# A change to a kernel

A Trainium2 kernel in raw Bass. Each change is traced through the code before it is run; then its result is given, and at the end why.

## The inputs

From the reference program:

~~~python
kernel_name = 'mk_adj_preln_d2_adj_r2_b6896c'
_drawn_inputs = setup_inputs
def setup_inputs(seed: int=0):
    np.random.seed(seed)
    _w = jnp.asarray
    def _rec_inputs():
        import jax
        import jax.numpy as jnp
        _gk = jax.random.key(seed)
        x = -0.000929 + 1 * jax.random.normal(jax.random.fold_in(_gk, 1), (4096, 128), jnp.float32)
        _a = jax.random.bernoulli(jax.random.fold_in(_gk, 2), 0.000976562, (4096, 4096))
        _af = _a.astype(jnp.float32)
        adj = _af
        return (x, adj)
    x, adj = _rec_inputs()
    def _L0_gnn_setup():
        import jax, jax.numpy as jnp
        import numpy as np
        N, IN_DIM, OUT_DIM, HEADS = (2048, 128, 128, 4)
        D_K = OUT_DIM // HEADS
        NEG_SLOPE = 0.2
        key = jax.random.key(seed)
        k1, k2, k3, k4, k5 = jax.random.split(key, 5)
        H = jax.random.normal(k1, (N, IN_DIM), dtype=jnp.float32)
        A = jax.random.randint(k2, (N, N), 0, 2).astype(jnp.float32)
        W = jax.random.normal(k3, (OUT_DIM, IN_DIM), dtype=jnp.float32) * (1.0 / np.sqrt(IN_DIM))
        a_l = jax.random.normal(k4, (HEADS, D_K), dtype=jnp.float32) * 0.1
        a_r = jax.random.normal(k5, (HEADS, D_K), dtype=jnp.float32) * 0.1
        return {'H': H, 'A': A, 'W': W, 'a_l': a_l, 'a_r': a_r}
    _L0_gnn_all = _L0_gnn_setup()
    _L0_gnn_in = {k: v for k, v in _L0_gnn_all.items() if k in ('W', 'a_l', 'a_r')}
    del _L0_gnn_all
    def _L1_gnn_setup():
        import jax, jax.numpy as jnp
        import numpy as np
        N, IN_FEAT, OUT_FEAT, H = (2048, 128, 128, 8)
        D = OUT_FEAT // H
        ADJ_DENSITY = 0.05
        key = jax.random.key(seed)
        kx, kw, kb, ka, kadj = jax.random.split(key, 5)
        x = jax.random.normal(kx, (N, IN_FEAT), dtype=jnp.float32)
        W = jax.random.normal(kw, (OUT_FEAT, IN_FEAT), dtype=jnp.float32) * (1.0 / np.sqrt(IN_FEAT))
        b = jax.random.normal(kb, (OUT_FEAT,), dtype=jnp.float32) * 0.01
        a = jax.random.normal(ka, (H, 2 * D), dtype=jnp.float32)
        adj_matrix = jax.random.bernoulli(kadj, ADJ_DENSITY, (N, N)).astype(jnp.float32)
        return {'x': x, 'W': W, 'b': b, 'a': a, 'adj_matrix': adj_matrix}
    _L1_gnn_all = _L1_gnn_setup()
    _L1_gnn_in = {k: v for k, v in _L1_gnn_all.items() if k in ('W', 'b', 'a')}
    del _L1_gnn_all
    return {'x': x, 'adj': adj, 'L0_gnn_W': _L0_gnn_in['W'], 'L0_gnn_a_l': _L0_gnn_in['a_l'], 'L0_gnn_a_r': _L0_gnn_in['a_r'], 'L1_gnn_W': _L1_gnn_in['W'], 'L1_gnn_b': _L1_gnn_in['b'], 'L1_gnn_a': _L1_gnn_in['a']}
def setup_inputs(seed=0):
    import zlib
    import numpy as np
    out = dict(_drawn_inputs(seed))
    spreads = {}
    factors = {'L0_gnn_a_l': 3.053, 'L1_gnn_b': 6.495}
    for name, (base, spread) in spreads.items():
        noise = np.random.default_rng([zlib.crc32(name.encode()), seed]).standard_normal(out[name].shape)
        drawn = base * np.exp(spread * noise) if base else spread * noise
        out[name] = jnp.asarray(drawn.astype(out[name].dtype))
    for name, factor in factors.items():
        out[name] = (out[name] * factor).astype(out[name].dtype)
    return out
~~~

## The kernel

This version passes the check below. Parts that the changes do not touch are left out, as marked.

~~~python
from contextlib import ExitStack
import concourse.bass as bass
from concourse import mybir
F32 = mybir.dt.float32
U32 = mybir.dt.uint32
I32 = mybir.dt.int32
BF16 = mybir.dt.bfloat16
ALU = mybir.AluOpType
ACT = mybir.ActivationFunctionType
AX_X = mybir.AxisListType.X
P = 128
N = 4096
D = 128
T = N // P
H0, H1 = 4, 8
D0, D1 = D // H0, D // H1
S0, S1 = D + 4 * H0, D + 4 * H1
SM = S1
SLOPE = 0.2
EPS = 1e-5
BIG = 1e30
# ... lines 22 to 27 stand in the diff
    m = Memory()
    def sb(name, shape, dt=F32):
        return ctx.enter_context(nc.sbuf_tensor(name, shape, dt))
    m.ident = sb("ident", [P, P])
    m.ones = sb("ones", [P, P])
    m.head0 = sb("head0", [P, H0])
    m.head1 = sb("head1", [P, H1])
    m.w_in = sb("w_in", [P, 2, D])
    m.a_in = sb("a_in", [P, 5])
    m.spread0 = sb("spread0", [P, 4 * H0])
    m.spread1 = sb("spread1", [P, 4 * H1])
    m.weights0 = sb("weights0", [P, S0])
    m.weights1 = sb("weights1", [P, S1])
    m.bias_row = sb("bias_row", [1, S1])
    m.eps = sb("eps", [P, 1])
    m.x_sb = sb("x_sb", [P, T, D])
    m.table = sb("table", [P, T, SM])
    m.stats = sb("stats", [P, T, 6])
    m.mean_var = sb("mean_var", [P, T, 2])
# ... lines 47 to 53 stand in the diff
        return ctx.enter_context(nc.semaphore(name))
    w_loaded, shapes, folded, on_pe, evacuated = (
        sem("w_loaded"), sem("shapes"), sem("folded"), sem("on_pe"), sem("evacuated"))
    with nc.Block() as block:
        @block.sync
        def _(sp):
            sp.dma_start(m.w_in[:, 0, :], W0[:, :]).then_inc(w_loaded, 16)
            sp.dma_start(m.w_in[:, 1, :], W1[:, :]).then_inc(w_loaded, 16)
            sp.dma_start(m.a_in[:, 0:1], ar.rearrange("h (d o) -> (h d) o", o=1)).then_inc(w_loaded, 16)
            sp.dma_start(m.a_in[:, 1:2], al.rearrange("h (d o) -> (h d) o", o=1)).then_inc(w_loaded, 16)
            sp.dma_start(m.a_in[:, 4:5], b1.rearrange("(d o) -> d o", o=1)).then_inc(w_loaded, 16)
            for half, col in ((1, 2), (0, 3)):
                for h in range(H1):
                    sp.dma_start(m.a_in[h * D1:(h + 1) * D1, col:col + 1],
                                 a1[h, half * D1:(half + 1) * D1].rearrange("(d o) -> d o", o=1)).then_inc(w_loaded, 16)
        @block.gpsimd
        def _(pool):
            pool.memset(m.ident[:, :], 0.0).then_inc(shapes, 1)
            pool.memset(m.ones[:, :], 1.0).then_inc(shapes, 1)
            pool.memset(m.head0[:, :], 1.0).then_inc(shapes, 1)
            pool.memset(m.head1[:, :], 1.0).then_inc(shapes, 1)
            pool.memset(m.eps[:, :], EPS).then_inc(shapes, 1)
            pool.wait_ge(shapes, 5)
            pool.affine_select(out=m.ident[:, :], in_=m.ident[:, :], compare_op=ALU.not_equal, fill=1.0,
                               base=0, pattern=[[-1, P]], channel_multiplier=1).then_inc(shapes, 1)
            for mask, heads, d in ((m.head0, H0, D0), (m.head1, H1, D1)):
                pool.affine_select(out=mask[:, :], in_=mask[:, :], compare_op=ALU.is_ge, fill=0.0,
                                   base=0, pattern=[[-d, heads]], channel_multiplier=1).then_inc(shapes, 1)
            pool.wait_ge(shapes, 8)
            for mask, heads, d in ((m.head0, H0, D0), (m.head1, H1, D1)):
                pool.affine_select(out=mask[:, :], in_=mask[:, :], compare_op=ALU.is_ge, fill=0.0,
                                   base=d - 1, pattern=[[d, heads]], channel_multiplier=-1).then_inc(shapes, 1)
        @block.vector
        def _(dve):
            dve.wait_ge(w_loaded, (5 + 2 * H1) * 16)
            dve.wait_ge(shapes, 10)
            for k in range(2):
                dve.tensor_scalar(m.spread0[:, 2 * k * H0:(2 * k + 1) * H0], m.head0[:, :], m.a_in[:, k:k + 1], None,
                                  ALU.mult).then_inc(folded, 1)
                dve.tensor_scalar(m.spread1[:, 2 * k * H1:(2 * k + 1) * H1], m.head1[:, :], m.a_in[:, 2 + k:3 + k],
                                  None, ALU.mult).then_inc(folded, 1)
            dve.wait_ge(folded, 4)
            for k in range(2):
                for sp_, h in ((m.spread0, H0), (m.spread1, H1)):
                    dve.tensor_scalar(sp_[:, (2 * k + 1) * h:(2 * k + 2) * h], sp_[:, 2 * k * h:(2 * k + 1) * h],
                                      SLOPE, None, ALU.mult).then_inc(folded, 1)
# ... lines 100 to 108 left out
        def _(pe):
            pe.wait_ge(w_loaded, (5 + 2 * H1) * 16)
            pe.wait_ge(shapes, 10)
            pe.transpose(m.psum[0][:, 0:D], m.w_in[:, 0, :], m.ident[:, :]).then_inc(on_pe, 1)
            pe.transpose(m.psum[1][:, 0:D], m.w_in[:, 1, :], m.ident[:, :]).then_inc(on_pe, 1)
            pe.wait_ge(folded, 8)
            pe.matmul(m.psum[2][:, 0:4 * H0], m.w_in[:, 0, :], m.spread0[:, :], start=True, stop=True).then_inc(on_pe, 1)
            pe.matmul(m.psum[3][:, 0:4 * H1], m.w_in[:, 1, :], m.spread1[:, :], start=True, stop=True).then_inc(on_pe, 1)
            pe.matmul(m.psum[4][0:1, 0:D], m.a_in[:, 4:5], m.ident[:, :], start=True, stop=True).then_inc(on_pe, 1)
            pe.matmul(m.psum[5][0:1, 0:4 * H1], m.a_in[:, 4:5], m.spread1[:, :], start=True, stop=True).then_inc(on_pe, 1)
def load_x(nc, ctx, m, x, tag):
    x_loaded = ctx.enter_context(nc.semaphore("x_loaded" + tag))
    with nc.Block() as block:
        @block.sync
        def _(sp):
            sp.dma_start(m.x_sb[:, :, :], x.rearrange("(t p) d -> p t d", p=P)).then_inc(x_loaded, 16)
            sp.wait_ge(x_loaded, 16)
def transform(nc, ctx, m, layer, tag):
    weights, cols = (m.weights0, S0) if layer == 0 else (m.weights1, S1)
    def sem(name):
        return ctx.enter_context(nc.semaphore(name + tag))
    stats_done, var_done, root_done, rstd_done, norm_done, turned, relu_done, product_done, stored = (
# ... lines 131 to 193 left out
def attend_any(nc, ctx, m, layer, adj, g, tag):
    heads, dh = (H0, D0) if layer == 0 else (H1, D1)
    def sem(name):
        return ctx.enter_context(nc.semaphore(name + tag))
    diag_done, spread_done, row_done, a_loaded, chain, shifted, exp_done, turned, turn_copied, summed, normed = (
        sem("diag_done"), sem("spread_done"), sem("row_done"), sem("a_loaded"), sem("chain"), sem("shifted"),
        sem("exp_done"), sem("turned"), sem("turn_copied"), sem("summed"), sem("normed"))
    STEPS = 7 if layer == 0 else 5
    with nc.Block() as block:
        @block.sync
        def _(sp):
            sp.dma_start(g.adj[:, :], adj[0:P, :]).then_inc(a_loaded, 16)
            with sp.Fori(1, heads * T) as k:
                sp.wait_ge(shifted, k)
                sp.dma_start(g.adj[:, :], adj[bass.ds((k % T) * P, P), :]).then_inc(a_loaded, 16)
# ... lines 209 to 220 left out
                    def step(ins):
                        ins.then_inc(chain, 1)
                        at[0] += 1
                        dve.wait_ge(chain, k * STEPS + at[0])
# ... lines 225 to 254 left out
        def _(act):
            with act.Fori(0, heads) as h:
                for c in range(NCH):
                    act.wait_ge(spread_done, h * NCH + c + 1)
                    act.activation(g.row[:, c * CHUNK:(c + 1) * CHUNK], m.psum[2][:, :], ACT.Copy).then_inc(row_done, 1)
                with act.Fori(0, T) as i:
                    k = h * T + i
                    act.wait_ge(shifted, k + 1)
                    act.activation(g.e[:, :], g.e[:, :], ACT.Exp, bias=g.top[:, 1:2],
                                   accum_out=g.top[:, 2:3]).then_inc(exp_done, 1)
        @block.tensor
        def _(pe):
            with pe.Fori(0, heads) as h:
                for c in range(NCH):
                    pe.wait_ge(diag_done, h * NCH + c + 1)
                    if c:
                        pe.wait_ge(row_done, h * NCH + c)
                    pe.matmul(m.psum[2][:, :], m.ones[:, :], g.diag[:, :, :], start=True, stop=True).then_inc(spread_done, 1)
                with pe.Fori(0, T) as i:
                    k = h * T + i
                    def turn(c):
                        if c >= 2:
                            pe.wait_ge(turn_copied, k * NCH + c - 1)
                        for b in range(BPC):
                            last = pe.transpose(m.psum[c % 2][:, b * P:(b + 1) * P],
                                                g.e[:, c * CHUNK + b * P:c * CHUNK + (b + 1) * P], m.ident[:, :])
                        last.then_inc(turned, 1)
                    pe.wait_ge(exp_done, k + 1)
                    turn(0)
                    for c in range(NCH):
                        if c + 1 < NCH:
                            turn(c + 1)
                        pe.wait_ge(turn_copied, k * NCH + c + 1)
                        for b in range(BPC):
                            blk = c * BPC + b
                            last = pe.matmul(m.psum[3][:, 0:dh], g.p_t[:, c % 2, b * P:(b + 1) * P],
                                             m.table[:, blk, bass.ds(h * dh, dh)], start=blk == 0, stop=blk == T - 1)
                        last.then_inc(summed, 1)
def finish_any(nc, ctx, m, layer, out, g, tag):
    def sem(name):
        return ctx.enter_context(nc.semaphore(name + tag))
    low, exp_done, high, added, written = sem("low"), sem("exp_done"), sem("high"), sem("added"), sem("written")
    flat = g.att[:, :, :].rearrange("p t d -> p (t d)")
    x_flat = m.x_sb[:, :, :].rearrange("p t d -> p (t d)")
    with nc.Block() as block:
        @block.vector
        def _(dve):
            if layer == 0:
                dve.tensor_scalar(g.e[:, :], flat, 0.0, None, ALU.min).then_inc(low, 1)
                dve.tensor_scalar(flat, flat, 0.0, -1.0, ALU.max, ALU.add).then_inc(high, 1)
                dve.wait_ge(high, 1)
                dve.wait_ge(exp_done, 1)
                dve.tensor_tensor(flat, flat, g.e[:, :], ALU.add).then_inc(high, 1)
                dve.wait_ge(high, 2)
            dve.tensor_tensor(x_flat, x_flat, flat, ALU.add).then_inc(added, 1)
        @block.scalar
        def _(act):
            if layer == 0:
                act.wait_ge(low, 1)
                act.activation(g.e[:, :], g.e[:, :], ACT.Exp).then_inc(exp_done, 1)
        @block.sync
        def _(sp):
            if layer == 1:
# ... lines 318 to 331 stand in the diff
    load_x(nc, ctx, m, x, "_any")
    for layer in range(2):
        transform(nc, ctx, m, layer, f"_nodes{layer}")
        attend_any(nc, ctx, m, layer, adj, g, f"_any{layer}")
        finish_any(nc, ctx, m, layer, out, g, f"_end{layer}")
def build(nc, x, adj, W0, al, ar, W1, b1, a1, out):
# ... lines 338 to 344 stand in the diff
    import numpy as _np
    import concourse.bacc as _bacc
    from concourse import mybir as _mybir
    from concourse.bass_utils import run_bass_kernel_spmd as _run
    nc = _bacc.Bacc("TRN2", target_bir_lowering=False, num_devices=1)
    arrays, args = {}, []
    for name in _INS:
        a = _np.ascontiguousarray(inputs[name])
        arrays[f"in_{name}_dram"] = a
        args.append(nc.dram_tensor(f"in_{name}_dram", a.shape, _mybir.dt.from_np(a.dtype), kind="ExternalInput").ap())
    for i, (shape, dtype) in enumerate(_OUTS):
        dt = _mybir.dt.from_np(_np.dtype(dtype))
        args.append(nc.dram_tensor(f"out_{i}_dram", shape, dt, kind="ExternalOutput").ap())
    build(nc, *args)
    r = _run(nc, [arrays], core_ids=[0])
    return r.results[0]["out_0_dram"]
~~~

## The check

Each version is built for the chip and then run in the instruction-level simulator with its race detector on. The run must end, and the outputs must be finite and agree with the reference within bounds. A version can fail by a data race, a semaphore race, a deadlock, NaN or inf, wrong values, a read of memory that it has not written, or a refusal by the build. The simulator fills memory that was never written with NaN and refuses most reads of bytes that still belong to an earlier tile.

## Change 1, to the kernel above

~~~diff
--- before.py
+++ after.py
@@ -22,6 +22,17 @@
 CHUNK = 512
 NCH = N // CHUNK
 BPC = CHUNK // P
+SEG = 1024
+NSEG = N // SEG
+FOUND = 8
+CAND = NSEG * FOUND
+K = 16
+EC = 5
+E = EC * P
+G0, G1 = D + 2 * H0, D + 2 * H1
+V0, V1 = D + H0, D + H1
+HIT = float(N)
+DEN_MAX = 1e30
 class Memory:
     pass
 def allocate(nc, ctx):
@@ -47,7 +58,8 @@
     m.rstd = sb("rstd", [P, T])
     m.normed = sb("normed", [P, 2, D])
     m.h_t = sb("h_t", [P, 2, P])
-    m.psum = [ctx.enter_context(nc.psum_tensor(f"bank{b}", [P, CHUNK], F32)) for b in range(8)]
+    m.psum_all = ctx.enter_context(nc.psum_tensor("psum_all", [P, 8 * CHUNK], F32))
+    m.psum = [m.psum_all[:, b * CHUNK:(b + 1) * CHUNK] for b in range(8)]
     return m
 def prepare(nc, ctx, m, W0, al, ar, W1, b1, a1):
     def sem(name):
@@ -318,14 +330,581 @@
                 sp.wait_ge(added, 1)
                 sp.dma_start(out.rearrange("(t p) d -> p t d", p=P), m.x_sb[:, :, :]).then_inc(written, 16)
                 sp.wait_ge(written, 16)
-def any_path(nc, ctx, m, x, adj, out):
+def allocate_sparse(nc, ctx):
+    f = Memory()
+    def sb(name, shape, dt=F32):
+        return ctx.enter_context(nc.sbuf_tensor(name, shape, dt))
+    f.adj = sb("adj_rows", [P, 3, N])
+    f.sign = sb("sign", [P, 2, N], BF16)
+    f.hit = sb("hit", [P, P], BF16)
+    f.ones_b = sb("ones_b", [64, P], BF16)
+    f.column = sb("column", [64, N], BF16)
+    f.before = sb("before", [P, P])
+    f.edge_no = sb("edge_no", [P, E])
+    f.my_edge = sb("my_edge", [P, EC, K])
+    f.slot_no = sb("slot_no", [P, K])
+    f.self_key = sb("self_key", [P, T])
+    f.ints = sb("ints", [P, E], I32)
+    f.sign_sum = sb("sign_sum", [P, T, 2])
+    f.cand = sb("cand", [P, 2, CAND])
+    f.last_found = sb("last_found", [P, T, NSEG])
+    f.rest = sb("rest", [P, CAND])
+    f.scrap = sb("scrap", [P, CAND])
+    f.scrap2 = sb("scrap2", [P, K])
+    f.degree = sb("degree", [P, T])
+    f.first = sb("first", [P, T])
+    f.end = sb("end", [P, T])
+    f.has_self = sb("has_self", [P, T])
+    f.rows = sb("rows", [P, 2 * K + 2 * H0])
+    f.row_scores = sb("row_scores", [P, T, 2 * H0])
+    f.self_sum = sb("self_sum", [P, T, 2 * H0])
+    f.ahead = sb("ahead", [P, 2, E])
+    f.member = sb("member", [P, 2, E])
+    f.member_t = sb("member_t", [P, 2, EC, P])
+    f.is_slot = sb("is_slot", [P, EC, K])
+    f.slot_val = sb("slot_val", [P, EC, K])
+    f.key = sb("key", [P, EC])
+    f.index = sb("index", [P, T, EC], U32)
+    f.edge_row = sb("edge_row", [P, 2, EC, 2 * H1])
+    f.gathered = sb("gathered", [P, 2, EC, G1])
+    f.pair = sb("pair", [P, EC, 2 * H1])
+    f.logit = sb("logit", [P, EC, H1])
+    f.value = sb("value", [P, 2, EC, V1])
+    f.sums = sb("sums", [P, T * V1])
+    f.den = sb("den", [P, T, H1])
+    f.total = sb("total", [P, D])
+    f.self_w = sb("self_w", [P, T])
+    f.full = sb("full", [P, 8])
+    f.full_sum = sb("full_sum", [P, 1])
+    f.flag = sb("flag", [1, 1], I32)
+    f.t0 = nc.dram_tensor("node_table0", (N, G0), F32).ap()
+    f.t1 = nc.dram_tensor("node_table1", (N, G1), F32).ap()
+    return f
+def one(i):
+    return bass.ds(i, 1)
+def sparse_constants(nc, ctx, m, f):
+    def sem(name):
+        return ctx.enter_context(nc.semaphore(name))
+    filled, copied = sem("filled"), sem("copied")
+    wide = f.adj[:, 0, :].bitcast(I32)
+    with nc.Block() as block:
+        @block.gpsimd
+        def _(pool):
+            pool.memset(f.hit[:, :], 0.0).then_inc(filled, 1)
+            pool.memset(f.ones_b[:, :], 1.0).then_inc(filled, 1)
+            pool.memset(f.before[:, :], 1.0).then_inc(filled, 1)
+            pool.iota(f.ints[:, :], [[1, E]], base=0, channel_multiplier=0).then_inc(filled, 1)
+            pool.iota(wide[0:1, :], [[64, N // 64], [0, 64]], base=0, channel_multiplier=0).then_inc(filled, 1)
+            pool.wait_ge(filled, 5)
+            pool.iota(wide[32:33, :], [[0, N // 64], [1, 64]], base=0, channel_multiplier=0).then_inc(filled, 1)
+            pool.wait_ge(filled, 6)
+            pool.iota(f.adj[:, 1, 0:EC * K].bitcast(I32), [[P, EC], [0, K]], base=0, channel_multiplier=1).then_inc(filled, 1)
+            pool.iota(f.adj[:, 2, 0:T].bitcast(I32), [[P, T]], base=N, channel_multiplier=1).then_inc(filled, 1)
+            pool.wait_ge(filled, 8)
+            pool.affine_select(out=f.hit[:, :], in_=f.hit[:, :], compare_op=ALU.not_equal, fill=HIT,
+                               base=0, pattern=[[-1, P]], channel_multiplier=1).then_inc(filled, 1)
+            pool.affine_select(out=f.before[:, :], in_=f.before[:, :], compare_op=ALU.is_gt, fill=0.0,
+                               base=0, pattern=[[1, P]], channel_multiplier=-1).then_inc(filled, 1)
+        @block.vector
+        def _(dve):
+            dve.memset(f.column[:, :], 0.0).then_inc(copied, 1)
+            dve.wait_ge(filled, 10)
+            dve.wait_ge(copied, 1)
+            dve.tensor_copy(f.column[0:1, :], wide[0:1, :]).then_inc(copied, 1)
+            dve.tensor_copy(f.column[32:33, :], wide[32:33, :]).then_inc(copied, 1)
+            dve.tensor_copy(f.edge_no[:, :], f.ints[:, :]).then_inc(copied, 1)
+            dve.tensor_copy(f.slot_no[:, :], f.ints[:, 0:K]).then_inc(copied, 1)
+            dve.tensor_copy(f.my_edge[:, :, :], f.adj[:, 1, 0:EC * K].bitcast(I32).rearrange("p (c k) -> p c k", c=EC)).then_inc(copied, 1)
+            dve.tensor_copy(f.self_key[:, :], f.adj[:, 2, 0:T].bitcast(I32)).then_inc(copied, 1)
+            dve.wait_ge(copied, 7)
+def publish(nc, ctx, m, f, layer):
+    def sem(name):
+        return ctx.enter_context(nc.semaphore(f"{name}_publish{layer}"))
+    sent, made, summed, folded = sem("sent"), sem("made"), sem("summed"), sem("folded")
+    dest, cols = (f.t0, G0) if layer == 0 else (f.t1, G1)
+    with nc.Block() as block:
+        @block.sync
+        def _(sp):
+            sp.dma_start(dest.rearrange("(t p) c -> p t c", p=P), m.table[:, :, 0:cols]).then_inc(sent, 16)
+            sp.wait_ge(sent, 16)
+        if layer == 0:
+            @block.vector
+            def _(dve):
+                dve.tensor_tensor(f.self_sum[:, :, :], m.table[:, :, D:D + 2 * H0], m.table[:, :, D + 2 * H0:S0],
+                                  ALU.add).then_inc(made, 1)
+                dve.wait_ge(made, 1)
+                dve.tensor_tensor(f.self_sum[:, :, 0:H0], f.self_sum[:, :, 0:H0], f.self_sum[:, :, H0:2 * H0],
+                                  ALU.max).then_inc(made, 1)
+                dve.wait_ge(made, 2)
+                for half in range(2):
+                    dve.tensor_tensor(f.row_scores[:, :, half * H0:(half + 1) * H0],
+                                      m.table[:, :, D + (2 + half) * H0:D + (3 + half) * H0],
+                                      f.self_sum[:, :, 0:H0], ALU.subtract).then_inc(made, 1)
+                dve.wait_ge(made, 4)
+        else:
+            @block.tensor
+            def _(pe):
+                for c in range(NCH):
+                    last = pe.matmul(m.psum[0][:, :], m.ones[:, :], m.table[:, c * BPC:(c + 1) * BPC, 0:D],
+                                     start=c == 0, stop=c == NCH - 1)
+                last.then_inc(summed, 1)
+            @block.vector
+            def _(dve):
+                dve.wait_ge(summed, 1)
+                dve.reduce_sum(f.total[:, :], m.psum[0][:, :].rearrange("p (b d) -> p d b", b=BPC), AX_X).then_inc(folded, 1)
+                dve.wait_ge(folded, 1)
+def find_and_attend0(nc, ctx, m, f, adj):
+    def sem(name):
+        return ctx.enter_context(nc.semaphore(name))
+    a_loaded = [sem("a_loaded0"), sem("a_loaded1")]
+    signed, keyed, searched = sem("signed"), sem("keyed"), sem("searched")
+    counted, ranked, placed, bounded, ahead_done = (
+        sem("counted"), sem("ranked"), sem("placed"), sem("bounded"), sem("ahead_done"))
+    member_done, spread, turned, member_t_done = sem("member_done"), sem("spread"), sem("turned_edges"), sem("member_t_done")
+    picking, indexed, row_copied = sem("picking"), sem("indexed"), sem("row_copied")
+    gathered = [sem("gathered0"), sem("gathered1")]
+    paired, logits_done, weighed, valued, summed, stored = (
+        sem("paired"), sem("logits_done"), sem("weighed"), sem("valued"), sem("summed"), sem("sums_stored"))
+    kept = sem("kept")
+    key_bank = [m.psum_all[:, 0:SEG], m.psum_all[:, SEG:2 * SEG]]
+    place_ps = m.psum[4][:, 0:1]
+    spread_ps = m.psum[5][:, 0:EC * 40].rearrange("p (c k) -> p c k", c=EC)
+    turn_ps, turn_last_ps = m.psum[6], m.psum[5][:, 256:256 + P]
+    sum_ps = m.psum[7][:, 0:V0]
+    W = 2 * K + 2 * H0
+    ACC = EC * 16
+    def steps(engine, step):
+        for i in range(4):
+            step(i, i % 2, i // 2, i < T, i >= 1, i >= 3)
+        with engine.Fori(2, T // 2 - 1) as j:
+            for u in range(2):
+                step(2 * j + u, u, j, True, True, True)
+        for i in range(T - 2, T + 3):
+            step(i, i % 2, i // 2, i < T, i - 1 < T, True)
+    def past(i, n):
+        return not isinstance(i, int) or i >= n
+    with nc.Block() as block:
+        @block.sync
+        def _(sp):
+            def load(i, u):
+                sp.dma_start(f.adj[:, u, :], adj[bass.ds(i * P, P), :]).then_inc(a_loaded[u], 16)
+            load(0, 0)
+            load(1, 1)
+            with sp.Fori(1, T // 2) as j:
+                for u in range(2):
+                    sp.wait_ge(signed, 2 * (2 * j + u - 1))
+                    load(2 * j + u, u)
+        @block.scalar
+        def _(act):
+            def sign(i, u, j, half):
+                if half == 0:
+                    act.wait_ge(a_loaded[u], 16 * j + 16)
+                    if past(i, 2):
+                        act.wait_ge(keyed, NSEG * (i - 1))
+                cols = slice(half * N // 2, (half + 1) * N // 2)
+                act.activation(f.sign[:, u, cols], f.adj[:, u, cols], ACT.Sign,
+                               accum_out=f.sign_sum[:, one(i), half:half + 1]).then_inc(signed, 1)
+            def step(i, u, j, search, pack, attend):
+                more = not isinstance(i, int) or i + 1 < T
+                v = 1 - u
+                if attend:
+                    act.wait_ge(logits_done, i - 2)
+                    if past(i, 5):
+                        act.wait_ge(summed, i - 4)
+                    act.activation(f.value[:, v, :, D:V0], f.logit[:, :, 0:H0], ACT.Exp).then_inc(weighed, 1)
+                if more:
+                    sign(i + 1, v, j + u, 0)
+                if pack:
+                    act.wait_ge(bounded, 2 * i)
+                    if past(i, 3):
+                        act.wait_ge(member_done, i - 2)
+                    act.activation(f.ahead[:, v, :], f.edge_no[:, :], ACT.Relu, scale=-1.0,
+                                   bias=f.first[:, one(i - 1)]).then_inc(ahead_done, 1)
+                if more:
+                    sign(i + 1, v, j + u, 1)
+                if attend:
+                    act.wait_ge(summed, i - 2)
+                    act.activation(f.sums[:, bass.ds((i - 3) * V0, V0)], sum_ps, ACT.Copy).then_inc(stored, 1)
+                if pack:
+                    act.wait_ge(turned, i)
+                    if past(i, 3):
+                        act.wait_ge(summed, i - 2)
+                    act.activation(f.member_t[:, v, 0:4, :], turn_ps, ACT.Copy).then_inc(member_t_done, 1)
+                    act.activation(f.member_t[:, v, 4, :], turn_last_ps, ACT.Copy).then_inc(member_t_done, 1)
+            sign(0, 0, 0, 0)
+            sign(0, 0, 0, 1)
+            steps(act, step)
+        @block.tensor
+        def _(pe):
+            def keys(i, u, seg):
+                pe.wait_ge(signed, 2 * i + 1 + seg // 2)
+                if past(i, 1) or seg >= 2:
+                    pe.wait_ge(searched, NSEG * i + seg - 1)
+                for b in range(2):
+                    cols = slice(seg * SEG + b * CHUNK, seg * SEG + (b + 1) * CHUNK)
+                    out_ps = key_bank[seg % 2][:, b * CHUNK:(b + 1) * CHUNK]
+                    pe.matmul(out_ps, f.hit[:, :], f.sign[:, u, cols], start=True, stop=False)
+                    last = pe.matmul(out_ps, f.ones_b[:, :], f.column[:, cols], start=False, stop=True)
+                last.then_inc(keyed, 1)
+            def step(i, u, j, search, pack, attend):
+                v = 1 - u
+                if search:
+                    keys(i, u, 0)
+                    keys(i, u, 1)
+                if pack:
+                    pe.wait_ge(counted, i)
+                    if past(i, 2):
+                        pe.wait_ge(bounded, 2 * (i - 1))
+                    pe.matmul(place_ps, f.before[:, :], f.degree[:, one(i - 1)], start=True, stop=True).then_inc(placed, 1)
+                if search:
+                    keys(i, u, 2)
+                    keys(i, u, 3)
+                if attend:
+                    pe.wait_ge(valued, i - 2)
+                    pe.wait_ge(weighed, i - 2)
+                    pe.wait_ge(member_t_done, 2 * (i - 2))
+                    if past(i, 4):
+                        pe.wait_ge(stored, i - 3)
+                    for c in range(EC):
+                        last = pe.matmul(sum_ps, f.member_t[:, v, c, :], f.value[:, v, c, 0:V0],
+                                         start=c == 0, stop=c == EC - 1)
+                    last.then_inc(summed, 1)
+                if pack:
+                    pe.wait_ge(member_done, i)
+                    pe.wait_ge(ranked, 6 * i)
+                    if past(i, 2):
+                        pe.wait_ge(row_copied, i - 1)
+                        pe.wait_ge(member_t_done, 2 * (i - 1))
+                    for c in range(EC):
+                        last = pe.matmul(spread_ps[:, c, :], f.member[:, v, c * P:(c + 1) * P], f.rows[:, :],
+                                         start=True, stop=True)
+                    last.then_inc(spread, 1)
+                    for c in range(EC):
+                        to = turn_ps[:, c * P:(c + 1) * P] if c < 4 else turn_last_ps
+                        last = pe.transpose(to, f.member[:, v, c * P:(c + 1) * P], m.ident[:, :])
+                    last.then_inc(turned, 1)
+            steps(pe, step)
+        @block.vector
+        def _(dve):
+            idle = dve.alloc_register("idle")
+            dve.reg_mov(idle, 0)
+            def wait_apart(semaphore, value):
+                dve.wait_ge(semaphore, value)
+                if not isinstance(value, int):
+                    dve.reg_add(idle, idle, 1)
+            def search(i, u, seg):
+                if past(i, 2) and seg == 0:
+                    wait_apart(kept, i - 1)
+                wait_apart(keyed, NSEG * i + seg + 1)
+                dve.max(f.cand[:, u, seg * FOUND:(seg + 1) * FOUND], key_bank[seg % 2]).then_inc(searched, 1)
+            def rank(i, u):
+                dve.wait_ge(searched, NSEG * (i + 1))
+                row = f.cand[:, u, :]
+                if past(i, 1):
+                    dve.wait_ge(spread, i)
+                    dve.wait_ge(counted, i)
+                dve.tensor_scalar(f.scrap[:, :], row, HIT, 0.0, ALU.is_ge, ALU.add,
+                                  accum_out=f.degree[:, one(i)]).then_inc(counted, 1)
+                dve.tensor_copy(f.last_found[:, one(i), :], row.rearrange("p (s k) -> p s k", k=FOUND)[:, :, FOUND - 1]
+                                ).then_inc(kept, 1)
+                dve.max(f.rows[:, 0:FOUND], row).then_inc(ranked, 1)
+                wait_apart(ranked, 6 * i + 1)
+                dve.match_replace(f.rest[:, :], f.rows[:, 0:FOUND], row, 0.0).then_inc(ranked, 1)
+                wait_apart(ranked, 6 * i + 2)
+                dve.max(f.rows[:, FOUND:K], f.rest[:, :]).then_inc(ranked, 1)
+                dve.tensor_copy(f.rows[:, 2 * K:W], f.row_scores[:, one(i), :]).then_inc(ranked, 1)
+                dve.wait_ge(ranked, 6 * i + 4)
+                dve.tensor_scalar(f.scrap2[:, :], f.rows[:, 0:K], f.self_key[:, one(i)], 0.0, ALU.is_equal, ALU.add,
+                                  accum_out=f.has_self[:, one(i)]).then_inc(ranked, 1)
+            def step(i, u, j, do_search, pack, attend):
+                v = 1 - u
+                if attend:
+                    dve.wait_ge(gathered[v], ACC * (j + u - 1))
+                    dve.wait_ge(row_copied, i - 2)
+                    if past(i, 4):
+                        dve.wait_ge(weighed, i - 3)
+                        dve.wait_ge(logits_done, i - 3)
+                    dve.tensor_tensor(f.pair[:, :, 0:2 * H0], f.gathered[:, v, :, D:G0], f.edge_row[:, v, :, 0:2 * H0],
+                                      ALU.add).then_inc(paired, 1)
+                    dve.wait_ge(paired, i - 2)
+                    dve.tensor_tensor(f.logit[:, :, 0:H0], f.pair[:, :, 0:H0], f.pair[:, :, H0:2 * H0],
+                                      ALU.max).then_inc(logits_done, 1)
+                if do_search:
+                    search(i, u, 0)
+                if pack:
+                    dve.wait_ge(placed, i)
+                    dve.wait_ge(counted, i)
+                    dve.tensor_copy(f.first[:, one(i - 1)], place_ps).then_inc(bounded, 1)
+                    dve.tensor_tensor(f.end[:, one(i - 1)], place_ps, f.degree[:, one(i - 1)], ALU.add).then_inc(bounded, 1)
+                    dve.wait_ge(bounded, 2 * i)
+                    dve.tensor_scalar(f.rows[:, K:2 * K], f.slot_no[:, :], f.first[:, one(i - 1)], None,
+                                      ALU.add).then_inc(ranked, 1)
+                if do_search:
+                    search(i, u, 1)
+                if attend:
+                    dve.wait_ge(weighed, i - 2)
+                    if past(i, 5):
+                        dve.wait_ge(summed, i - 4)
+                    dve.tensor_tensor(
+                        f.value[:, v, :, 0:D].rearrange("p c (h d) -> p c h d", h=H0),
+                        f.gathered[:, v, :, 0:D].rearrange("p c (h d) -> p c h d", h=H0),
+                        f.value[:, v, :, D:V0][:, :, :, None].to_broadcast([P, EC, H0, D0]),
+                        ALU.mult).then_inc(valued, 1)
+                if pack:
+                    dve.wait_ge(ahead_done, i)
+                    if past(i, 3):
+                        dve.wait_ge(turned, i - 2)
+                    dve.scalar_tensor_tensor(out=f.member[:, v, :], in0=f.edge_no[:, :], scalar=f.end[:, one(i - 1)],
+                                             in1=f.ahead[:, v, :], op0=ALU.is_lt, op1=ALU.is_gt).then_inc(member_done, 1)
+                if do_search:
+                    search(i, u, 2)
+                    search(i, u, 3)
+                if pack:
+                    dve.wait_ge(spread, i)
+                    if past(i, 2):
+                        dve.wait_ge(indexed, i - 1)
+                    dve.tensor_tensor(f.is_slot[:, :, :], f.my_edge[:, :, :], spread_ps[:, :, K:2 * K],
+                                      ALU.is_equal).then_inc(picking, 1)
+                    dve.wait_ge(picking, 3 * (i - 1) + 1)
+                    dve.tensor_tensor(f.slot_val[:, :, :], f.is_slot[:, :, :], spread_ps[:, :, 0:K],
+                                      ALU.mult).then_inc(picking, 1)
+                    dve.wait_ge(picking, 3 * (i - 1) + 2)
+                    dve.reduce_sum(f.key[:, :], f.slot_val[:, :, :], AX_X).then_inc(picking, 1)
+                    dve.wait_ge(picking, 3 * (i - 1) + 3)
+                    dve.tensor_scalar(f.index[:, one(i - 1), :], f.key[:, :], -HIT, 0.0, ALU.add, ALU.max).then_inc(indexed, 1)
+                    dve.tensor_copy(f.edge_row[:, v, :, 0:2 * H0], spread_ps[:, :, 2 * K:W]).then_inc(row_copied, 1)
+                if do_search:
+                    rank(i, u)
+            steps(dve, step)
+        @block.gpsimd
+        def _(pool):
+            def gather(t, v):
+                pool.wait_ge(indexed, t + 1)
+                if past(t, 2):
+                    pool.wait_ge(valued, t - 1)
+                for c in range(EC):
+                    pool.indirect_dma_start(out=f.gathered[:, v, c, 0:G0], out_offset=None, in_=f.t0[:, :],
+                                            in_offset=bass.IndirectOffsetOnAxis(ap=f.index[:, t, c:c + 1], axis=0)
+                                            ).then_inc(gathered[v], 16)
+            for t in range(T):
+                gather(t, t % 2)
+def finish0(nc, ctx, m, f):
+    def sem(name):
+        return ctx.enter_context(nc.semaphore(name))
+    chain, low, exp_done = sem("finish0_chain"), sem("finish0_low"), sem("finish0_exp")
+    sums = f.sums[:, 0:T * V0].rearrange("p (t v) -> p t v", t=T)
+    part = f.adj[:, 0, :].rearrange("p (t d) -> p t d", t=T)
+    neg = f.adj[:, 1, :].rearrange("p (t d) -> p t d", t=T)
+    with nc.Block() as block:
+        @block.vector
+        def _(dve):
+            at = [0]
+            def link(ins):
+                at[0] += 1
+                ins.then_inc(chain, 1)
+                dve.wait_ge(chain, at[0])
+            link(dve.tensor_scalar(f.self_w[:, :], f.has_self[:, :], -1.0, 1.0, ALU.mult, ALU.add))
+            link(dve.tensor_tensor(part, m.table[:, :, 0:D], f.self_w[:, :, None].to_broadcast([P, T, D]), ALU.mult))
+            link(dve.tensor_tensor(part, part, sums[:, :, 0:D], ALU.add))
+            link(dve.tensor_tensor(f.den[:, :, 0:H0], sums[:, :, D:V0], f.self_w[:, :, None].to_broadcast([P, T, H0]), ALU.add))
+            link(dve.tensor_scalar(f.sums[:, 0:T * H0].rearrange("p (t h) -> p t h", t=T), f.den[:, :, 0:H0], DEN_MAX, 0.0,
+                                   ALU.is_le, ALU.add, accum_out=f.full[:, 0:1]))
+            link(dve.reciprocal(f.den[:, :, 0:H0], f.den[:, :, 0:H0]))
+            for h in range(H0):
+                dve.tensor_tensor(part[:, :, h * D0:(h + 1) * D0], part[:, :, h * D0:(h + 1) * D0],
+                                  f.den[:, :, h:h + 1].to_broadcast([P, T, D0]), ALU.mult).then_inc(chain, 1)
+            at[0] += H0
+            dve.wait_ge(chain, at[0])
+            dve.tensor_scalar(neg, part, 0.0, None, ALU.min).then_inc(low, 1)
+            link(dve.tensor_scalar(part, part, 0.0, -1.0, ALU.max, ALU.add))
+            link(dve.tensor_tensor(m.x_sb[:, :, :], m.x_sb[:, :, :], part, ALU.add))
+            dve.wait_ge(exp_done, 1)
+            link(dve.tensor_tensor(m.x_sb[:, :, :], m.x_sb[:, :, :], neg, ALU.add))
+        @block.scalar
+        def _(act):
+            act.wait_ge(low, 1)
+            act.activation(neg, neg, ACT.Exp).then_inc(exp_done, 1)
+def attend1(nc, ctx, m, f):
+    def sem(name):
+        return ctx.enter_context(nc.semaphore(name + "_l1"))
+    ahead_done, member_done, spread, turned, member_t_done, row_copied = (
+        sem("ahead_done"), sem("member_done"), sem("spread"), sem("turned"), sem("member_t_done"), sem("row_copied"))
+    gathered = [sem("gathered0"), sem("gathered1")]
+    paired, logits_done, weighed, less_one, valued, summed, stored = (
+        sem("paired"), sem("logits_done"), sem("weighed"), sem("less_one"), sem("valued"), sem("summed"), sem("stored"))
+    spread_ps = m.psum[5][:, 0:EC * 2 * H1].rearrange("p (c k) -> p c k", c=EC)
+    turn_ps, turn_last_ps = m.psum[6], m.psum[5][:, 256:256 + P]
+    sum_ps = m.psum[7][:, 0:V1]
+    ACC = EC * 16
+    def steps(engine, step):
+        for i in range(4):
+            step(i, i % 2, i // 2, True, i >= 1)
+        with engine.Fori(2, T // 2) as j:
+            for u in range(2):
+                step(2 * j + u, u, j, True, True)
+        step(T, 0, T // 2, False, True)
+    def past(i, n):
+        return not isinstance(i, int) or i >= n
+    with nc.Block() as block:
+        @block.scalar
+        def _(act):
+            def step(i, u, j, pack, attend):
+                v = 1 - u
+                if pack:
+                    if past(i, 2):
+                        act.wait_ge(member_done, i - 1)
+                    act.activation(f.ahead[:, u, :], f.edge_no[:, :], ACT.Relu, scale=-1.0,
+                                   bias=f.first[:, one(i)]).then_inc(ahead_done, 1)
+                    act.wait_ge(turned, i + 1)
+                    if past(i, 2):
+                        act.wait_ge(summed, i - 1)
+                    act.activation(f.member_t[:, u, 0:4, :], turn_ps, ACT.Copy).then_inc(member_t_done, 1)
+                    act.activation(f.member_t[:, u, 4, :], turn_last_ps, ACT.Copy).then_inc(member_t_done, 1)
+                if attend:
+                    act.wait_ge(logits_done, i)
+                    if past(i, 2):
+                        act.wait_ge(less_one, i - 1)
+                    act.activation(f.pair[:, :, 0:H1], f.logit[:, :, :], ACT.Exp).then_inc(weighed, 1)
+                    act.wait_ge(summed, i)
+                    act.activation(f.sums[:, bass.ds((i - 1) * V1, V1)], sum_ps, ACT.Copy).then_inc(stored, 1)
+            steps(act, step)
+        @block.tensor
+        def _(pe):
+            def step(i, u, j, pack, attend):
+                v = 1 - u
+                if pack:
+                    pe.wait_ge(member_done, i + 1)
+                    if past(i, 1):
+                        pe.wait_ge(row_copied, i)
+                        pe.wait_ge(member_t_done, 2 * i)
+                    for c in range(EC):
+                        last = pe.matmul(spread_ps[:, c, :], f.member[:, u, c * P:(c + 1) * P],
+                                         m.table[:, one(i), D + 2 * H1:S1], start=True, stop=True)
+                    last.then_inc(spread, 1)
+                    for c in range(EC):
+                        to = turn_ps[:, c * P:(c + 1) * P] if c < 4 else turn_last_ps
+                        last = pe.transpose(to, f.member[:, u, c * P:(c + 1) * P], m.ident[:, :])
+                    last.then_inc(turned, 1)
+                if attend:
+                    pe.wait_ge(valued, i)
+                    pe.wait_ge(member_t_done, 2 * i)
+                    if past(i, 2):
+                        pe.wait_ge(stored, i - 1)
+                    for c in range(EC):
+                        last = pe.matmul(sum_ps, f.member_t[:, v, c, :], f.value[:, v, c, :], start=c == 0, stop=c == EC - 1)
+                    last.then_inc(summed, 1)
+            steps(pe, step)
+        @block.vector
+        def _(dve):
+            def step(i, u, j, pack, attend):
+                v = 1 - u
+                if pack:
+                    dve.wait_ge(ahead_done, i + 1)
+                    if past(i, 2):
+                        dve.wait_ge(turned, i - 1)
+                    dve.scalar_tensor_tensor(out=f.member[:, u, :], in0=f.edge_no[:, :], scalar=f.end[:, one(i)],
+                                             in1=f.ahead[:, u, :], op0=ALU.is_lt, op1=ALU.is_gt).then_inc(member_done, 1)
+                if attend:
+                    dve.wait_ge(gathered[v], ACC * (j + u))
+                    dve.wait_ge(row_copied, i)
+                    if past(i, 2):
+                        dve.wait_ge(less_one, i - 1)
+                    dve.tensor_tensor(f.value[:, v, :, 0:2 * H1], f.gathered[:, v, :, D:G1], f.edge_row[:, v, :, :],
+                                      ALU.add).then_inc(paired, 1)
+                    dve.wait_ge(paired, i)
+                    dve.tensor_tensor(f.logit[:, :, :], f.value[:, v, :, 0:H1], f.value[:, v, :, H1:2 * H1],
+                                      ALU.max).then_inc(logits_done, 1)
+                if pack:
+                    dve.wait_ge(spread, i + 1)
+                    dve.tensor_copy(f.edge_row[:, u, :, :], spread_ps).then_inc(row_copied, 1)
+                if attend:
+                    dve.wait_ge(weighed, i)
+                    dve.wait_ge(logits_done, i)
+                    if past(i, 3):
+                        dve.wait_ge(summed, i - 2)
+                    dve.tensor_scalar(f.value[:, v, :, D:V1], f.pair[:, :, 0:H1], 1.0, None, ALU.subtract).then_inc(less_one, 1)
+                    dve.wait_ge(less_one, i)
+                    dve.tensor_tensor(
+                        f.value[:, v, :, 0:D].rearrange("p c (h d) -> p c h d", h=H1),
+                        f.gathered[:, v, :, 0:D].rearrange("p c (h d) -> p c h d", h=H1),
+                        f.value[:, v, :, D:V1][:, :, :, None].to_broadcast([P, EC, H1, D1]),
+                        ALU.mult).then_inc(valued, 1)
+            steps(dve, step)
+        @block.gpsimd
+        def _(pool):
+            for t in range(T):
+                if t >= 2:
+                    pool.wait_ge(valued, t - 1)
+                for c in range(EC):
+                    pool.indirect_dma_start(out=f.gathered[:, t % 2, c, 0:G1], out_offset=None, in_=f.t1[:, :],
+                                            in_offset=bass.IndirectOffsetOnAxis(ap=f.index[:, t, c:c + 1], axis=0)
+                                            ).then_inc(gathered[t % 2], 16)
+def finish1(nc, ctx, m, f, out):
+    def sem(name):
+        return ctx.enter_context(nc.semaphore(name))
+    chain, added, written, tallied, flagged = (
+        sem("finish1_chain"), sem("finish1_added"), sem("written"), sem("tallied"), sem("flagged"))
+    sums = f.sums[:, 0:T * V1].rearrange("p (t v) -> p t v", t=T)
+    part = f.adj[:, 0, :].rearrange("p (t d) -> p t d", t=T)
+    scrap = f.adj[:, 1, :]
+    with nc.Block() as block:
+        @block.vector
+        def _(dve):
+            at = [0]
+            def link(ins):
+                at[0] += 1
+                ins.then_inc(chain, 1)
+                dve.wait_ge(chain, at[0])
+            link(dve.tensor_scalar(f.den[:, :, :], sums[:, :, D:V1], float(N), None, ALU.add))
+            link(dve.tensor_scalar(scrap[:, 0:T * H1].rearrange("p (t h) -> p t h", t=T), f.den[:, :, :], DEN_MAX, 0.0,
+                                   ALU.is_le, ALU.add, accum_out=f.full[:, 1:2]))
+            link(dve.reciprocal(f.den[:, :, :], f.den[:, :, :]))
+            link(dve.tensor_tensor(part, sums[:, :, 0:D], f.total[:, None, :].to_broadcast([P, T, D]), ALU.add))
+            for h in range(H1):
+                dve.tensor_tensor(part[:, :, h * D1:(h + 1) * D1], part[:, :, h * D1:(h + 1) * D1],
+                                  f.den[:, :, h:h + 1].to_broadcast([P, T, D1]), ALU.mult).then_inc(chain, 1)
+            at[0] += H1
+            dve.wait_ge(chain, at[0])
+            dve.tensor_tensor(m.x_sb[:, :, :], m.x_sb[:, :, :], part, ALU.add).then_inc(added, 1)
+            link(dve.tensor_scalar(scrap[:, 0:T * NSEG], f.last_found[:, :, :].rearrange("p t s -> p (t s)"), HIT, 0.0, ALU.is_lt, ALU.add, accum_out=f.full[:, 2:3]))
+            link(dve.tensor_scalar(scrap[:, 0:T], f.degree[:, :], float(K), 0.0, ALU.is_le, ALU.add, accum_out=f.full[:, 3:4]))
+            link(dve.tensor_scalar(scrap[:, 0:T], f.end[:, :], float(E), 0.0, ALU.is_le, ALU.add, accum_out=f.full[:, 4:5]))
+            link(dve.tensor_tensor(scrap[:, 0:T], f.sign_sum[:, :, 0], f.sign_sum[:, :, 1], ALU.add))
+            link(dve.tensor_tensor(scrap[:, 0:T], scrap[:, 0:T], f.degree[:, :], ALU.is_equal))
+            link(dve.reduce_sum(f.full[:, 5:6], scrap[:, 0:T], AX_X))
+            link(dve.reduce_sum(f.full_sum[:, :], f.full[:, 0:6], AX_X))
+            dve.wait_ge(tallied, 1)
+            every = float(P * T * (H0 + H1 + NSEG + 3))
+            dve.tensor_scalar(f.flag[0:1, 0:1], m.psum[0][0:1, 0:1], every, None, ALU.not_equal).then_inc(flagged, 1)
+            dve.wait_ge(flagged, 1)
+        @block.tensor
+        def _(pe):
+            pe.wait_ge(chain, 4 + H1 + 7)
+            pe.matmul(m.psum[0][0:1, 0:1], f.full_sum[:, :], m.ones[:, 0:1], start=True, stop=True).then_inc(tallied, 1)
+        @block.sync
+        def _(sp):
+            sp.wait_ge(added, 1)
+            sp.dma_start(out.rearrange("(t p) d -> p t d", p=P), m.x_sb[:, :, :]).then_inc(written, 16)
+            sp.wait_ge(written, 16)
+def sparse_path(nc, ctx, m, f, x, adj, out):
+    load_x(nc, ctx, m, x, "")
+    sparse_constants(nc, ctx, m, f)
+    transform(nc, ctx, m, 0, "_0")
+    publish(nc, ctx, m, f, 0)
+    find_and_attend0(nc, ctx, m, f, adj)
+    finish0(nc, ctx, m, f)
+    transform(nc, ctx, m, 1, "_1")
+    publish(nc, ctx, m, f, 1)
+    attend1(nc, ctx, m, f)
+    finish1(nc, ctx, m, f, out)
+def any_path(nc, ctx, m, f, x, adj, out):
     def sb(name, shape, dt=F32):
         return ctx.enter_context(nc.sbuf_tensor(name, shape, dt))
     g = Memory()
-    g.adj = sb("any_adj", [P, N])
-    g.e = sb("any_e", [P, N])
-    g.row = sb("any_row", [P, N])
-    g.att = sb("any_att", [P, T, D])
+    g.adj = f.adj[:, 0, :]
+    g.e = f.adj[:, 1, :]
+    g.row = f.adj[:, 2, :]
+    g.att = f.sums[:, 0:T * D].rearrange("p (t d) -> p t d", t=T)
     g.diag = sb("any_diag", [P, BPC, P])
     g.p_t = sb("any_p_t", [P, 2, CHUNK])
     g.top = sb("any_top", [P, 4])
@@ -338,7 +917,11 @@
     with ExitStack() as ctx:
         m = allocate(nc, ctx)
         prepare(nc, ctx, m, W0, al, ar, W1, b1, a1)
-        any_path(nc, ctx, m, x, adj, out)
+        f = allocate_sparse(nc, ctx)
+        sparse_path(nc, ctx, m, f, x, adj, out)
+        failed = nc.values_load(f.flag[0:1, 0:1], min_val=0, max_val=1, skip_runtime_bounds_check_because="0 or 1")
+        with nc.If(failed > 0):
+            any_path(nc, ctx, m, f, x, adj, out)
 _INS = ['x', 'adj', 'L0_gnn_W', 'L0_gnn_a_l', 'L0_gnn_a_r', 'L1_gnn_W', 'L1_gnn_b', 'L1_gnn_a']
 _OUTS = [((4096, 128), 'float32')]
 def kernel(**inputs):
~~~

### Trace

1. Hunks, in order.
 - Constants: SEG=1024, NSEG=4, CAND=32, K=16, EC=5, E=640, G0=136, G1=144, V0=132, V1=136.
 - `m.psum`: eight bank tensors become slices of one `psum_all`.
 - `allocate_sparse`: about 40 SBUF buffers and two DRAM tables.
 - New blocks: `sparse_constants`, `publish`, `find_and_attend0`, `finish0`, `attend1`, `finish1`, with their semaphores.
 - `any_path`: `g.adj/e/row/att` become views of `f.adj` and `f.sums`.
 - `build`: the sparse path runs first, then `values_load` of the flag and `nc.If`.

2. Space. `m` holds about 44 KB per partition. The large parts of `f` are `adj` 49152, `sign` 16384, `column` 8192, ahead/member/member_t 15360, `gathered` 5760, `value` 5440 and `sums` 17408; all of `f` is about 132.5 KB. With `any_diag` and `any_p_t` the total is near 183 KB, against about 208 KiB usable. It fits. The printed semaphores come to roughly 134, and their tags keep names distinct.

3. Constants. Is every byte written before use? `wide[0:1]` and `wide[32:33]` are filled by iota, and DVE waits `filled` 10, the full count (5+1+2+2). `column` is zeroed over all 64 partitions before rows 0 and 32 are copied, behind `copied` 1. Values such as 63*64=4032 and HIT=4096 are exact in bf16, so key = 4096·sign + column, at most 8191, is exact in fp32 PSUM. `before[p,j]=1` for p<j gives an exclusive prefix. This closes.

4. Search pipeline. PE waits `searched >= 4i+seg-1`; tile 1 segment 0 waits 3, which is tile 0 segment 2, the last user of that bank pair. ACT waits `keyed >= 4(i-1)` before `sign[u]` is reused: tile 2 waits 4, tile 0 complete. SP waits `signed >= 2(i-1)`: tile 2 waits 2, both halves of tile 0. `a_loaded[u]` expects 16(j+1), and no two loads of one slot are in flight. `cand[u]` is reread only behind `kept` and later DVE waits. This closes.

5. Rank and pack. `ranked` gains five increments in `rank` and one in the next step's pack, so 6i is exact when PE waits for it. `rows` is overwritten by `rank(i)` only after `spread >= i`. For i=1, `placed` 1, `counted` 1, `bounded` 2, `ahead_done` 1 and `member_done` 1 all belong to tile 0. Reuse of `ahead[v]` waits `member_done i-2`, and of `member[v]` waits `turned i-2`; both name tile i-3, the same slot. Sound.

6. Attend in layer 0, tile i-3. `gathered[v] >= 80(j+u-1)`: i=3 (j=1,u=1) gives 80, tile 0; i=4 (j=2,u=0) gives 80, tile 1 on slot 1; i=30 gives 80·14, tile 27, the 14th on slot 1. The five gathers share a semaphore, but only the full total is awaited, and the next use of the slot waits `valued t-1`. `value[v]` is rewritten after `summed i-4`, tile i-5. Trips run 0–3, then j=2..14 covers 4–29, then 30–34, so all 32 tiles are attended.

7. Does the pipeline cycle? In one step DVE search 0 lets `place` proceed; DVE search 1 lets key segment 3 proceed; `ahead` needs `bounded`, already issued by DVE; the sums need `valued`; the spread needs `member`. ACT reaches its stores after PE's sum, and PE's waits on ACT stores name the previous step. No back edge appears.

8. Bank 5. `spread_ps` takes columns 0–199 and `turn_last_ps` columns 256–383. Can PE's fifth transpose meet DVE's reads? `spread` is incremented before the transposes, and DVE waits only for `spread`. The bytes are disjoint, yet the Trainium skill states that engines must be kept apart by bank and quadrant, not by address. No wait orders the pair; ACT's read of `turn_last_ps` beside DVE's reads stands likewise. In layer 0 DVE performs two 1024-wide searches between `member` and its `spread` wait, so PE is normally finished; in layer 1 four bank-6 transposes precede the fifth, while DVE copies only 80 columns. Numerically, each spread matmul is complete with its own start and stop, so cleared bits lose nothing. It remains a hazard if unordered same-bank access is reported.

9. Layer 1. Is the early scratch write `f.value[:, v, :, 0:2 * H1]` safe against the sum of tile i-3? The explicit `summed i-2` wait comes later. However, DVE first waits `ahead_done i+1`, which ACT issues after its previous step waited `summed i-1`. At i=32 there is no pack, but step 31 already waited `ahead_done` 32, behind `summed` 30, tile 29. Ordered. `gathered[v]` waits 80(j+u): i=1 gives 80 and i=32 gives 1280, the sixteenth tile of slot 1.

10. Numbers. Padding edges have key 0, so the index is max(-4096,0)=0: in bounds, finite, and multiplied by a zero `member_t`. Layer 0 uses the self logit as shift and adds the missing self edge with `self_w`; layer 1 adds `exp-1` terms to `total` and N. A 128-row tile averages 512 edges, 640 is over five deviations away, and K=16 is rarely exceeded. A segment of eight hits is possible, and then the flag fires.

11. Finish and flag. In `finish1` chain counts are 4+8+7=19, as PE waits. All six summed columns of `full` are written. Per partition 32·19=608, times 128 is 77824, equal to `every`. If the flag fires, `any_path` reloads x and rewrites out. Its views cover [P,N] and T·D=4096 of 4352 columns in `sums`.

12. Operands. Pool touches only SBUF and DRAM; DVE instructions with two tensor inputs take at most one from PSUM. Activation copies a [P,512] PSUM slice to [P,4,128]: equal counts, though the builder's shape rule is not shown. The left-out bodies of `transform` and `attend_any` are not judged.

13. Weighing. Every slot, count and trip bound agrees. The riskiest access is the fifth transpose into bank 5 beside DVE's spread reads: byte-disjoint, usually apart in time, and the next spread is closed by `pe.wait_ge(row_copied, i - 1)` and `member_t_done`. No certain failure was found; a pass is forecast, with a bank conflict the chief alternative.

Verdict before the run: it passes the check (chance of passing: 67 in 100).

### Result

The version failed with a data race.

~~~text
PsumBankConflict: PSUM bank conflict (core 0): DVE READ(psum_all) and the earlier PE WRITE(psum_all) both use PSUM bank 5, partitions 0-31, and nothing orders them: the earlier instruction is PE instruction #113 and engine DVE is only synchronized with PE instructions through #108.
Prior Instruction I-729 :  PE Matmult out=[dt.float32@psum_all_set+2816:[[4096, 128], [1, 128]]] in=[dt.float32@ident_set:[[128, 128], [1, 128]], dt.float32@member_set+512:[[1280, 128], [1, 128]]] start_tensor_calc=True stop_tensor_calc=True is_transpose=True tile_size=(128, 128) tile_position=(0, 0)  update:S[turned_edges]++1
Current Instruction I-1162 : DVE TensorTensor wait:S[spread]>=1 out=[dt.float32@is_slot_set:[[80, 128], [1, 80]]] in=[dt.float32@my_edge_set:[[80, 128], [1, 80]], dt.float32@psum_all_set+2576:[[4096, 128], [40, 5], [1, 16]]] op=AluOpType.is_equal  update:S[picking]++1
~~~

## Trying a fix

Step 8 found this fault. PE instruction #113, the fifth transpose, writes bank 5 from byte offset 2816, column 256; the DVE `is_equal` reads that bank's spread columns after `spread` 1, which covers PE only through #108. A repair must also separate ACT's copy of `turn_last_ps`, in both layers.

~~~diff
--- before.py
+++ after.py
@@ -470,5 +470,5 @@
     place_ps = m.psum[4][:, 0:1]
     spread_ps = m.psum[5][:, 0:EC * 40].rearrange("p (c k) -> p c k", c=EC)
-    turn_ps, turn_last_ps = m.psum[6], m.psum[5][:, 256:256 + P]
+    turn_ps, turn_last_ps = m.psum[6], m.psum[4][:, 256:256 + P]
     sum_ps = m.psum[7][:, 0:V0]
     W = 2 * K + 2 * H0
@@ -556,4 +556,5 @@
                     if past(i, 2):
                         pe.wait_ge(bounded, 2 * (i - 1))
+                        pe.wait_ge(member_t_done, 2 * (i - 1))
                     pe.matmul(place_ps, f.before[:, :], f.degree[:, one(i - 1)], start=True, stop=True).then_inc(placed, 1)
                 if search:
@@ -734,5 +735,5 @@
         sem("paired"), sem("logits_done"), sem("weighed"), sem("less_one"), sem("valued"), sem("summed"), sem("stored"))
     spread_ps = m.psum[5][:, 0:EC * 2 * H1].rearrange("p (c k) -> p c k", c=EC)
-    turn_ps, turn_last_ps = m.psum[6], m.psum[5][:, 256:256 + P]
+    turn_ps, turn_last_ps = m.psum[6], m.psum[4][:, 256:256 + P]
     sum_ps = m.psum[7][:, 0:V1]
     ACC = EC * 16
~~~

Bank 5 then holds only the spread. In layer 0, bank 4 alternates: DVE's place reads precede `member_done`, hence the transpose; the new wait puts ACT's copy before the next place matmul. That copy belongs to the previous step, so no cycle forms. Layer 1 leaves bank 4 otherwise unused. No space is added. The remaining risk is a later fault hidden by this early stop, since layer 1 and the flag have not run. Chance of passing: 77 in 100.

The patched version passed the check.

The pass confirms that the conflict is gone; the version was not run on a chip. The patch cures it by separating the regions, and its new wait orders bank 4's next use. It gives up overlap between the layer 0 place matmul and ACT's previous turned copies. The forecast's "byte offset 2816" is wrong: the message counts fp32 elements, and 5·512 + 256 = 2816 is column 256 of bank 5. The forecast's "Layer 1 leaves bank 4 otherwise unused" holds in the printed blocks `publish`, `attend1` and `finish1`; the body of `transform` is left out, so for that block it is a guess. No run tested the layer 1 hunk alone.

## Why change 1 failed

The deciding rule is in the Trainium skill's PSUM page: accesses by two engines must be ordered per bank and 32-partition quadrant, not per address. The conflicting lines are new. In the kernel before the change, `attend_any` turned into banks 0 and 1 alternately, and a wait on `turn_copied` stood before each reuse.

A chip is exposed as well: the PSUM page measured same-bank, same-quadrant overlap at disjoint columns as an error with mostly wrong read data. Whether these instructions overlap in time was not run.

The trace in hindsight. Step 8 wrote "No wait orders the pair", and then excused it with "PE is normally finished". Step 13 repeated "usually apart in time". Timing is not an order, and the check states that a race detector is on. The bank rule that step 8 cited already decided the case at the first packed trip, i=1.

The timing argument was also incomplete. At i=32 `do_search` is false, so DVE issues `member` and goes to the `spread` wait with no search between them.

Step 7 is wrong in one detail. Search 0 does not release the place matmul, which waits `counted`, and later `bounded`. Search 0 releases key segment 2, through `searched` 4i+1. No cycle follows from that correction. Step 4 says that `cand[u]` is reread behind `kept`; the `kept` wait in `search` stands before `cand[u]` is rewritten.

ACT's read beside DVE's, also named in step 8, falls in a separate bank in the patched version.

To carry over. When two PSUM regions share a bank, list each engine's accesses by bank and quadrant, reads included. Require that every cross-engine pair that meets in one bank and quadrant is ordered by semaphores, directly or through a chain of waits, or by a draining barrier. Disjoint columns or a likely time gap do not replace that order.
